# A change to a kernel

A Trainium2 kernel in raw Bass. Each change is traced through the code before it is run; then its result is given, and at the end why.

## The reference

~~~python
import numpy as np
import jax
import jax.numpy as jnp
def _softmax(x, axis=-1):
    return jax.nn.softmax(x, axis=axis)
def _gelu(x):
    return jax.nn.gelu(x, approximate=True)
def _silu(x):
    return jax.nn.silu(x)
def _sigmoid(x):
    return jax.nn.sigmoid(x)
def _layernorm(x, axis=-1, eps=1e-05):
    m = jnp.mean(x, axis=axis, keepdims=True)
    v = jnp.var(x, axis=axis, keepdims=True)
    return (x - m) / jnp.sqrt(v + eps)
def _scatter_add(tgt, idx, src, axis=0):
    return tgt.at[idx].add(src)
def _segment_sum(src, seg, n):
    return jax.ops.segment_sum(src, seg, n)
kernel_name = 'mk_macaron_d1_jaxref_r8_ae8249'
def setup_inputs(seed: int=0):
    np.random.seed(seed)
    _w = jnp.asarray
    def _L0_attn_setup():
        import jax, jax.numpy as jnp
        import numpy as np
        B, L, H, U = (4, 512, 128, 128)
        key = jax.random.key(seed)
        k0, k1, k2, k3 = jax.random.split(key, 4)
        inputs = jax.random.normal(k0, (B, L, H), dtype=jnp.float32)
        W_rkv = jax.random.normal(k1, (H, 3 * U), dtype=jnp.float32) / np.sqrt(H)
        b_rkv = jnp.zeros((3 * U,), dtype=jnp.float32)
        W_o = jax.random.normal(k2, (U, H), dtype=jnp.float32) / np.sqrt(U)
        b_o = jnp.zeros((H,), dtype=jnp.float32)
        r_min, r_max = (0.9, 0.999)
        u = jax.random.uniform(k3, (U,), dtype=jnp.float32)
        nu_log = jnp.log(-0.5 * jnp.log(u * (r_max ** 2 - r_min ** 2) + r_min ** 2))
        gamma_log = jnp.zeros((U,), dtype=jnp.float32)
        return {'inputs': inputs, 'W_rkv': W_rkv, 'b_rkv': b_rkv, 'W_o': W_o, 'b_o': b_o, 'nu_log': nu_log, 'gamma_log': gamma_log}
    _L0_attn_in = _L0_attn_setup()
    def _L0_ffn_setup():
        import jax, jax.numpy as jnp
        import numpy as np
        EPS = 1e-06
        N_EXPERTS = 8
        def _rms_norm(x, scale, eps=EPS):
            mean_sq = jnp.mean(x.astype(jnp.float32) ** 2, axis=-1, keepdims=True)
            s = scale.astype(jnp.float32) * jax.lax.rsqrt(mean_sq + eps)
            return x * s.astype(x.dtype)
        def _dist2(x, y):
            nx = jnp.sum(x ** 2, axis=-1)[..., :, None]
            ny = jnp.sum(y ** 2, axis=-1)[..., None, :]
            return nx + ny - 2.0 * (x @ y.T)
        key = jax.random.key(seed)
        ks = jax.random.split(key, 5)
        dim, hidden, E = (128, 256, N_EXPERTS)
        x = jax.random.normal(ks[0], (4, 256, dim), dtype=jnp.float32)
        scale = jnp.ones((dim,), dtype=jnp.float32)
        centroids = jax.random.normal(ks[1], (E, dim), dtype=jnp.float32)
        up_w = jax.random.normal(ks[2], (E, dim, hidden * 2), dtype=jnp.float32) * dim ** (-0.5)
        down_w = jax.random.normal(ks[3], (E, hidden, dim), dtype=jnp.float32) * hidden ** (-0.5)
        return {'x': x, 'scale': scale, 'centroids': centroids, 'up_w': up_w, 'down_w': down_w}
    _L0_ffn_in = _L0_ffn_setup()
    _d = {'L0_attn_inputs': _L0_attn_in['inputs'], 'L0_attn_W_rkv': _L0_attn_in['W_rkv'], 'L0_attn_b_rkv': _L0_attn_in['b_rkv'], 'L0_attn_W_o': _L0_attn_in['W_o'], 'L0_attn_b_o': _L0_attn_in['b_o'], 'L0_attn_nu_log': _L0_attn_in['nu_log'], 'L0_attn_gamma_log': _L0_attn_in['gamma_log'], 'L0_ffn_scale': _L0_ffn_in['scale'], 'L0_ffn_centroids': _L0_ffn_in['centroids'], 'L0_ffn_up_w': _L0_ffn_in['up_w'], 'L0_ffn_down_w': _L0_ffn_in['down_w']}
    _x0 = _d['L0_attn_inputs']
    _d['L0_attn_inputs'] = jax.random.normal(jax.random.fold_in(jax.random.key(seed), 1), (8, 512, 128), dtype=_x0.dtype)
    del _x0
    return _d
def reference(L0_attn_inputs, L0_attn_W_rkv, L0_attn_b_rkv, L0_attn_W_o, L0_attn_b_o, L0_attn_nu_log, L0_attn_gamma_log, L0_ffn_scale, L0_ffn_centroids, L0_ffn_up_w, L0_ffn_down_w):
    def _L0_attn_ref(inputs, W_rkv, b_rkv, W_o, b_o, nu_log, gamma_log):
        import jax, jax.numpy as jnp
        import numpy as np
        B, L, H, U = (4, 512, 128, 128)
        rkv = jnp.einsum('blh,hu->blu', inputs, W_rkv) + b_rkv
        r, k, v = jnp.split(rkv, 3, axis=-1)
        r = jax.nn.sigmoid(r)
        k = jnp.exp(k)
        kv = k * v
        u = jnp.concatenate([kv, k], axis=-1)
        nu = jnp.exp(jnp.concatenate([nu_log, nu_log]))
        gamma = jnp.exp(nu_log + gamma_log) - 1.0
        lam = jnp.exp(-nu)
        a = jnp.broadcast_to(lam, u.shape)
        def combine(c1, c2):
            a1, x1 = c1
            a2, x2 = c2
            return (a1 * a2, x1 * a2 + x2)
        _, y = jax.lax.associative_scan(combine, (a, u), axis=1)
        u1, u2 = jnp.split(y, 2, axis=-1)
        x = (u1 + gamma * kv) / (u2 + gamma * k + 1e-06) * r
        return jnp.einsum('blu,uh->blh', x, W_o) + b_o
    def _L0_ffn_ref(x, scale, centroids, up_w, down_w):
        import jax, jax.numpy as jnp
        import numpy as np
        EPS = 1e-06
        N_EXPERTS = 8
        def _rms_norm(x, scale, eps=EPS):
            mean_sq = jnp.mean(x.astype(jnp.float32) ** 2, axis=-1, keepdims=True)
            s = scale.astype(jnp.float32) * jax.lax.rsqrt(mean_sq + eps)
            return x * s.astype(x.dtype)
        def _dist2(x, y):
            nx = jnp.sum(x ** 2, axis=-1)[..., :, None]
            ny = jnp.sum(y ** 2, axis=-1)[..., None, :]
            return nx + ny - 2.0 * (x @ y.T)
        skip = x
        xn = _rms_norm(x, scale)
        ids = jnp.argmin(_dist2(xn, centroids), axis=-1)
        out = jnp.zeros_like(x)
        for e in range(N_EXPERTS):
            h = jnp.einsum('bsd,dh->bsh', xn, up_w[e])
            a, g = jnp.split(h, 2, axis=-1)
            y = jnp.einsum('bsh,hd->bsd', a * jax.nn.silu(g), down_w[e])
            out = jnp.where((ids == e)[..., None], y, out)
        return out + skip
    x = L0_attn_inputs
    x = x + 0.5 * _L0_ffn_ref(_layernorm(x, axis=-1), L0_ffn_scale, L0_ffn_centroids, L0_ffn_up_w, L0_ffn_down_w)
    x = x + _L0_attn_ref(_layernorm(x, axis=-1), L0_attn_W_rkv, L0_attn_b_rkv, L0_attn_W_o, L0_attn_b_o, L0_attn_nu_log, L0_attn_gamma_log)
    x = x + 0.5 * _L0_ffn_ref(_layernorm(x, axis=-1), L0_ffn_scale, L0_ffn_centroids, L0_ffn_up_w, L0_ffn_down_w)
    return x
_drawn_inputs = setup_inputs
def setup_inputs(seed=0):
    import zlib
    import numpy as np
    out = dict(_drawn_inputs(seed))
    spreads = {'L0_attn_b_rkv': (0.0, 0.1),
     'L0_attn_b_o': (0.0, 0.1),
     'L0_attn_gamma_log': (0.0, 2.0),
     'L0_ffn_scale': (1.0, 0.2)}
    factors = {}
    for name, (base, spread) in spreads.items():
        noise = np.random.default_rng([zlib.crc32(name.encode()), seed]).standard_normal(out[name].shape)
        drawn = base * np.exp(spread * noise) if base else spread * noise
        out[name] = jnp.asarray(drawn.astype(out[name].dtype))
    for name, factor in factors.items():
        out[name] = (out[name] * factor).astype(out[name].dtype)
    return out
~~~

## The kernel

This version passes the check below. Parts that the changes do not touch are left out, as marked.

~~~python
import concourse.bass as bass
import numpy as np
from concourse import mybir
from contextlib import ExitStack
F32 = mybir.dt.float32
F32R = mybir.dt.float32r
BF16 = mybir.dt.bfloat16
I32 = mybir.dt.int32
U8 = mybir.dt.uint8
ALU = mybir.AluOpType
ACT = mybir.ActivationFunctionType
AX = mybir.AxisListType
P = 128
B, L, D = 8, 512, 128
E, HID = 8, 256
TOKENS = B * L
TILES = TOKENS // P
BT = L // P
SLOT_TILES = TILES + E - 1
FFNS = 2
LN_EPS, RMS_EPS, DEN_EPS = 1e-5, 1e-6, 1e-6
ROUND = 1.5 * 2.0 ** 23
GATHER_BUFS = 4
DVE_SUMS = 2
XT_BUFS = 3
HT_BUFS = 4
Y_AHEAD = 2
DOWN_LAG = 4
HID_BUFS = 3
OUT_GROUP = 3
OUT_BUFS = 2 * OUT_GROUP
OUT_GROUPS = SLOT_TILES // OUT_GROUP
X_GROUPS = 4
X_TILES = TILES // X_GROUPS
DEPTH = 4
ROW_GROUPS = 2
ROW_TILES = TILES // ROW_GROUPS
ROW_BATCHES = B // ROW_GROUPS
UP_CHUNKS = 4
UP_CHUNK = E * 2 * HID // UP_CHUNKS
ROW_W = 144
ALPHA, BETA, TOKEN = D, D + 1, D + 2
GROUPS2 = ((0, 2), (2, 4), (4, 6), (6, 8))
LOAD_TILES = 3
LOADS = SLOT_TILES // LOAD_TILES
REGION = TILES + 1
EMPTY = E * REGION
ROW_BYTES = 4 * ROW_W
TILE_BYTES = P * ROW_BYTES
def sure(batches):
    return -(-max(0, batches * L - E * (P - 1)) // P)
FIRST_LIST = sure(GROUPS2[2][1])
class Counter:
    def __init__(self, engine, sem):
        self.engine, self.sem, self.n = engine, sem, 0
    def mark(self, instruction):
        instruction.then_inc(self.sem, 1)
        self.n += 1
        return self.n
    def after(self, n):
        self.engine.wait_ge(self.sem, n)
def macaron(nc, x_in, w_rkv, b_rkv, w_o, b_o, nu_log, gamma_log, ffn_scale, centroids, up_w, down_w, out):
    xn_dram = nc.dram_tensor("xn_scratch", (TOKENS, D), F32, kind="Internal").ap()
    slot_dram = nc.dram_tensor("slot_scratch", ((EMPTY + 1) * P, ROW_W), F32, kind="Internal").ap()
    y_dram = nc.dram_tensor("y_scratch", (SLOT_TILES * P, D), F32, kind="Internal").ap()
    x_tiles = x_in.rearrange("b (t p) d -> p (b t) d", p=P)
    out_rows = out.rearrange("b l d -> (b l) d")
    xn_tiles = xn_dram.rearrange("(t p) d -> p t d", p=P)
    slot_tiles = slot_dram.rearrange("(t p) w -> p t w", p=P)
    slot_bytes = slot_dram.bitcast(U8).rearrange("r w -> (r w)")
    y_tiles = y_dram.rearrange("(t p) d -> p t d", p=P)
    with ExitStack() as ctx:
        def sb(name, shape, dt=F32):
            return ctx.enter_context(nc.sbuf_tensor(name, shape, dt))
        def pb(name):
            return ctx.enter_context(nc.psum_tensor(name, [P, 512], F32))
        def sem(name):
            return ctx.enter_context(nc.semaphore(name))
        x_xn = sb("x_xn", [P, 2 * TILES * D])
        x = x_xn[:, 0:TILES * D].rearrange("p (t d) -> p t d", d=D)
        xn = x_xn[:, TILES * D:2 * TILES * D].rearrange("p (t d) -> p t d", d=D)
        slot_rows2 = x_xn[:, 0:SLOT_TILES * ROW_W].rearrange("p (t w) -> p t w", w=ROW_W)
        rows_mem = sb("rows_mem", [P, TILES * ROW_W])
        rows_out = rows_mem[:, :].rearrange("p (t w) -> p t w", w=ROW_W)
        route_mem = rows_mem[:, :].bitcast(BF16)
        slot_w, tile_w = TILES * P, SLOT_TILES * TILES
        in_slot = route_mem[:, 0:slot_w].rearrange("p (g s t) -> p g s t", g=X_GROUPS, t=X_TILES)
        in_tile = route_mem[:, slot_w:slot_w + tile_w].rearrange("p (s t) -> p s t", t=TILES)
        tok_id = route_mem[:, slot_w + tile_w:slot_w + 3 * tile_w].rearrange("p (s t) -> p s t", t=TILES)
        empty_row = sb("empty_row", [P, ROW_W])
        out_rows2 = rows_mem[:, :].rearrange("p (n d) -> p n d", d=D)
        out_rest = x_xn[:, SLOT_TILES * ROW_W:SLOT_TILES * ROW_W + 3 * D].rearrange("p (n d) -> p n d", d=D)
        up_raw = sb("up_raw", [P, E, 2 * HID])
        down_raw = sb("down_raw", [P, E, 2, D])
        up_hi = sb("up_hi", [P, E * 2 * HID], F32R)
        up_lo = sb("up_lo", [P, E * 2 * HID], F32R)
        down_half = sb("down_half", [P, E * 2 * D])
        wrkv = sb("wrkv", [D, 3 * P])
        wo = sb("wo", [P, D])
        den_eps = sb("den_eps", [P, 1])
        bo_row = sb("bo_row", [1, BT * D])
        bo_hi = sb("bo_hi", [1, BT * D], F32R)
        bo_lo = sb("bo_lo", [1, BT * D], F32R)
        ones_r = sb("ones_r", [1, P], F32R)
        cent = sb("cent", [E, D])
        cent_t = sb("cent_t", [D, E])
        cent_sq = sb("cent_sq", [D, E])
        cent_two = sb("cent_two", [D, E])
        cent_rhs = sb("cent_rhs", [D, E])
        cnorm = sb("cnorm", [P, E])
        cols = sb("cols", [P, 8])
        nu_c, gam_c, scale_c, br_c, bk_c, bv_c = (cols[:, i:i + 1] for i in range(6))
        lam = sb("lam", [P, 1])
        gamma = sb("gamma", [P, 1])
        neg_br = sb("neg_br", [P, 1])
        col_tmp = sb("col_tmp", [P, 2])
        lam_row = sb("lam_row", [P, L])
        ident = sb("ident", [P, P])
        ones_f = sb("ones_f", [P, TILES * E])
        ones_b = sb("ones_b", [P, P], BF16)
        not_before = sb("not_before", [P, P], BF16)
        iota_slot = sb("iota_slot", [P, P, X_TILES], BF16)
        iota_tile = sb("iota_tile", [P, SLOT_TILES, TILES], BF16)
        iota_tok_tile = sb("iota_tok_tile", [P, TILES], BF16)
        iota_j = sb("iota_j", [P, 1])
        n_groups = len(GROUPS2)
        n_levels = n_groups + 1
        n_segs = n_levels * E
        offset = sb("offset", [P, n_levels + 1, E])
        full = sb("full", [P, n_levels + 1, E])
        n_new = sb("n_new", [P, n_levels, E])
        seg_start = sb("seg_start", [P, n_segs + 1])
        seg_tile = sb("seg_tile", [P, n_segs + 1])
        seg_step = sb("seg_step", [P, n_segs + 1])
        started = sb("started", [P, n_segs + 1])
        tile_sum = sb("tile_sum", [P, 2])
        tile_id = sb("tile_id", [P, 2], I32)
        tile_b = sb("tile_b", [P, 2])
        tile_q = sb("tile_q", [P, 2])
        pad_row = sb("pad_row", [P, E], I32)
# ... lines 141 to 147 left out
        def row_stats(name, kinds, n):
            return {"n": n, "kinds": kinds, "stats": sb(f"{name}_stats", [P, kinds, n, 6]),
                    **{k: sb(f"{name}_{k}", [P, kinds, n]) for k in ("mean", "diff", "var")},
                    **{k: sb(f"{name}_{k}", [P, kinds + 1, n]) for k in ("arg", "log", "tmp", "val", "bias")}}
# ... lines 152 to 183 left out
        def slot_rows(f, j):
            return slot_rows2[:, j, 0:D] if f else gathered[:, j % GATHER_BUFS, :]
        def out_buf(j):
            full = TILES * ROW_W // D
            return out_rows2[:, j, :] if j < full else out_rest[:, j - full, :]
# ... lines 189 to 196 left out
        u_k = up_raw[:, 6:8, :]
        num = sb("num", [P, 2, L])
        den = sb("den", [P, L])
        den_r = sb("den_r", [P, 2, L])
        att_mem = down_raw[:, :, :, :].rearrange("p e c d -> p (e c d)").rearrange("p (i k l) -> p i k l", i=2, k=2)
        inv, gate_t = att_mem[:, 0, :, :], att_mem[:, 1, :, :]
        tr = [pb(f"tr{i}") for i in range(2)]
        up_ps = [pb(f"up_ps{i}") for i in range(2)]
# ... lines 205 to 289 left out
        inv_ready = sem("inv_ready")
        gate_ready = sem("gate_ready")
        att_done = sem("att_done")
        x1_ready = sem("x1_ready")
        x2_ready = sem("x2_ready")
        out_stored = sem("out_stored")
        def xn_written(engine, f, b):
            if f == 0:
                engine.wait_ge(xn_act_ready, b + 1)
                engine.wait_ge(xn_pool_ready, b + 1)
            else:
                engine.wait_ge(xn_act_ready, B + b + 1)
        def tile_here(engine, f, j):
            if f:
                engine.wait_ge(slots_loaded[j // LOAD_TILES], 16 * LOAD_TILES)
            else:
                engine.wait_ge(tile_gathered[j % GATHER_BUFS], 16 * (j // GATHER_BUFS + 1))
# ... lines 307 to 334 left out
            def pad_tiles():
                sp.wait_ge(listed, 2)
                for e in range(E):
                    first = nc.values_load(pad_row[0:1, e:e + 1], engines=(mybir.EngineType.SP,), min_val=0,
                                           max_val=(EMPTY - 1) * TILE_BYTES,
                                           skip_runtime_bounds_check_because="a row in or just behind the tiles of an expert")
                    sp.dma_start(slot_bytes[bass.ds(first, TILE_BYTES)].rearrange("(p w) -> p w", p=P),
                                 empty_row[:, :].bitcast(U8)).then_inc(padded, 16)
            def load_tile(k):
                late = int(k >= FIRST_LIST)
                for g, (b0, b1) in enumerate(GROUPS2):
                    if k == (sure(b0) if g else 0):
                        sp.wait_ge(scattered[g], 16 * BT * (b1 - b0))
                if k == sure(B):
                    sp.wait_ge(padded, 16 * E)
                    sp.wait_ge(prefilled, 16)
                over, had = (min(B, ((n * ROW_W - 1) // L + 1) if n else 0) for n in (k + 1, k))
                if over > had:
                    xn_written(sp, 1, over - 1)
                    sp.wait_ge(xn_transposed, B + over)
                first = nc.values_load(tile_id[k:k + 1, late:late + 1], engines=(mybir.EngineType.SP,), min_val=0,
                                       max_val=EMPTY * TILE_BYTES, skip_runtime_bounds_check_because="cut at the empty tile")
                sp.dma_start(slot_rows2[:, k, :].bitcast(U8),
                             slot_bytes[bass.ds(first, TILE_BYTES)].rearrange("(p w) -> p w", p=P)
                             ).then_inc(slots_loaded[k // LOAD_TILES], 16)
            sp.wait_ge(listed, 1)
            for k in range(SLOT_TILES):
                if k == FIRST_LIST:
                    pad_tiles()
                load_tile(k)
            sp.wait_ge(out_stored, 16 * SLOT_TILES)
        @block.gpsimd
        def _(pool):
            step = Counter(pool, const_made)
            step.mark(pool.memset(ident[:, :], 0.0))
            step.mark(pool.memset(ones_b[:, :], 1.0))
            step.mark(pool.memset(ones_f[:, :], 1.0))
            step.mark(pool.memset(not_before[:, :], -1.0))
            made = step.mark(pool.memset(within[:, :, :], 1.0))
            step.after(made)
            step.mark(pool.affine_select(out=ident[:, :], in_=ident[:, :], compare_op=ALU.not_equal, fill=1.0,
                                         base=0, pattern=[[-1, P]], channel_multiplier=1))
            step.mark(pool.affine_select(out=not_before[:, :], in_=not_before[:, :], compare_op=ALU.is_ge, fill=0.0,
                                         base=0, pattern=[[-1, P]], channel_multiplier=1))
            step.mark(pool.memset(within[:, :, 0:1], 0.0))
            low = dict(allow_small_or_imprecise_dtypes=True)
            step.mark(pool.iota(iota_slot[:, :, :], [[1, P], [0, X_TILES]], base=0, channel_multiplier=0, **low))
            step.mark(pool.iota(iota_tile[:, :, :], [[1, SLOT_TILES], [0, TILES]], base=0, channel_multiplier=0, **low))
            step.mark(pool.iota(iota_part[:, :], [[0, 1]], base=1, channel_multiplier=1, **low))
            step.mark(pool.iota(iota_tok_tile[:, :], [[P, TILES]], base=0, channel_multiplier=0, **low))
            step.mark(pool.iota(rank_code[:, :, :], [[-1, E], [0, TILES]], base=E, channel_multiplier=0, **low))
            step.mark(pool.iota(iota_j[:, :], [[0, 1]], base=0, channel_multiplier=1, **low))
            step.mark(pool.iota(offset[:, 0, :], [[REGION * P, E]], base=0, channel_multiplier=0, **low))
            step.after(step.mark(pool.memset(empty_row[:, :], 0.0)))
            pool.memset(empty_row[:, TOKEN:TOKEN + 1].bitcast(I32), TOKENS).then_inc(rows_filled, 1)
            for b in range(B):
                g, i0 = b // ROW_BATCHES, BT * (b % ROW_BATCHES)
                pool.wait_ge(rows_ready, g + 1)
                r = first_rows[g]
                for i in range(2, BT):
                    last = pool.tensor_scalar(xn[:, BT * b + i, :], x[:, BT * b + i, :], r["val"][:, 1, i0 + i:i0 + i + 1],
                                              r["bias"][:, 1, i0 + i:i0 + i + 1], ALU.mult, ALU.add)
                last.then_inc(xn_pool_ready, 1)
            def gather_x(j):
                pool.indirect_dma_start(gathered[:, j % GATHER_BUFS, :], None, xn_dram,
                                        bass.IndirectOffsetOnAxis(ap=src_tok[:, j:j + 1], axis=0)
                                        ).then_inc(tile_gathered[j % GATHER_BUFS], 16)
            def scatter_rows(b):
                g = [b0 <= b < b1 for b0, b1 in GROUPS2].index(True)
                pool.wait_ge(pos2_ready, g + 1)
                xn_written(pool, 1, b)
                pool.wait_ge(ab_ready, 2 * (b + 1))
                for t in range(BT * b, BT * (b + 1)):
                    pool.indirect_dma_start(slot_dram, bass.IndirectOffsetOnAxis(ap=pos2[:, t:t + 1], axis=0),
                                            rows_out[:, t, :], None).then_inc(scattered[g], 16)
            def gather_y(t):
                pool.indirect_dma_start(xn[:, t, :], None, y_dram,
                                        bass.IndirectOffsetOnAxis(ap=pos_i[:, t:t + 1], axis=0)
                                        ).then_inc(y_gathered[t // BT], 16)
            def scatter_out(j):
                pool.wait_ge(y_ready, SLOT_TILES + j + 1)
                token = slot_rows2[:, j, TOKEN:TOKEN + 1].bitcast(I32)
                pool.indirect_dma_start(out_rows, bass.IndirectOffsetOnAxis(ap=token, axis=0),
                                        out_buf(j), None, bounds_check=TOKENS - 1,
                                        oob_is_err=False).then_inc(out_stored, 16)
            def denominator(b):
                pool.wait_ge(u_k_ready, b + 1)
                pool.wait_ge(ex_ready, b + 1)
                step.after(step.mark(pool.tensor_tensor(den[:, :], u_k[:, b % 2, :], gk[:, b % 2, :], ALU.add)))
                if b >= 2:
                    pool.wait_ge(inv_ready, b - 1)
                pool.tensor_tensor(den_r[:, b % 2, :], den[:, :], ex_r1[:, b % 2, :], ALU.mult).then_inc(den_ready, 1)
            def gated(b):
                if b < DVE_SUMS:
                    pool.wait_ge(num_ready, b + 1)
                else:
                    pool.wait_ge(gkv_ready, b - DVE_SUMS + 1)
                    pool.wait_ge(u_kv_ready, b + 1)
                    step.after(step.mark(pool.tensor_tensor(num[:, b % 2, :], num[:, b % 2, :], u_kv[:, b % 2, :], ALU.add)))
                pool.wait_ge(inv_ready, b + 1)
                if b >= 2:
                    pool.wait_ge(att_done, b - 1)
                pool.tensor_tensor(gate_t[:, b % 2, :], num[:, b % 2, :], inv[:, b % 2, :], ALU.mult).then_inc(gate_ready, 1)
            pool.wait_ge(route_ready, 1)
            pool.wait_ge(xn_stored, 16 * B)
            for j in range(SLOT_TILES):
                if j >= GATHER_BUFS:
                    pool.wait_ge(xt_transposed, j - GATHER_BUFS + 1)
                gather_x(j)
            pool.memset(rows_out[:, :, TOKEN + 1:ROW_W], 0.0).then_inc(tokens_filled, 1)
            pool.iota(rows_out[:, :, TOKEN:TOKEN + 1].bitcast(I32), [[P, TILES]], base=0, channel_multiplier=1).then_inc(tokens_filled, 1)
            for s in range(2):
                pool.wait_ge(y_stored[s], 16 * sum(1 for g in range(OUT_GROUPS) if g % 2 == s))
            for t in range(Y_AHEAD * BT):
                gather_y(t)
            for i in range(B + 2):
                if 2 <= i < B + 2:
                    denominator(i - 2)
                if i + Y_AHEAD < B:
                    for t in range(BT * (i + Y_AHEAD), BT * (i + Y_AHEAD + 1)):
                        gather_y(t)
                if i == 7:
                    pool.wait_ge(tokens_filled, 2)
                    scatter_rows(0)
                if i in (8, 9):
                    scatter_rows(i - 7)
                if 2 <= i < B + 2:
                    gated(i - 2)
            for b in range(3, B):
                scatter_rows(b)
            for j in range(SLOT_TILES):
                tile_here(pool, 1, j)
                scatter_out(j)
        @block.scalar
        def _(act):
            step = Counter(act, act_step)
            act.preload_act_table_set("natural_log_exp_and_others")
            def columns():
                act.wait_ge(cols_loaded, 16 * 5)
                a = step.mark(nc.scalar.activation(col_tmp[:, 0:1], nu_c, ACT.Exp))
                nc.scalar.activation(col_tmp[:, 1:2], nu_c, ACT.Exp, bias=gam_c).then_inc(act_setup, 1)
                step.after(a)
                nc.scalar.activation(lam[:, :], col_tmp[:, 0:1], ACT.Exp, scale=-1.0).then_inc(act_setup, 1)
                nc.scalar.mul(neg_br[:, :], br_c, -1.0).then_inc(act_setup, 1)
            def transposed_copy(f, b):
                n = B * f + b
                act.wait_ge(xn_transposed, n + 1)
                if n >= 2:
                    act.wait_ge(scored, n - 1)
                nc.scalar.copy(xn_t[:, n % 2, :], (tr[1] if f else tr[n % 2])[:, :]).then_inc(xn_t_ready, 1)
            def base(t):
                b = t // BT
                xn_written(act, 0, b)
                last = nc.scalar.activation(x[:, t, :], x[:, t, :], ACT.Identity,
                                            bias=base_b[:, t:t + 1], scale=base_s[:, t:t + 1])
                if t % BT == BT - 1:
                    last.then_inc(base_ready, 1)
            def base_rows(j):
                tile_here(act, 1, j)
                g = min(len(GROUPS2) - 1, ((j + 1) * D - 1) // (BT * ROW_W) // 2)
                act.wait_ge(scattered[g], 16 * BT * (GROUPS2[g][1] - GROUPS2[g][0]))
                row = slot_rows2[:, j, :]
                nc.scalar.activation(out_buf(j), row[:, 0:D], ACT.Identity, bias=row[:, BETA:BETA + 1],
                                     scale=row[:, ALPHA:ALPHA + 1]).then_inc(base2_ready, 1)
            def token_parts():
                act.wait_ge(in_tile_ready, 1)
                nc.scalar.activation(tok_id[:, SLOT_TILES:2 * SLOT_TILES, :], in_tile[:, :, :], ACT.Copy,
                                     scale=iota_part[:, :]).then_inc(tok_part_ready, 1)
            def seed(n, r):
                act.wait_ge(args_ready, n + 1)
                step.after(step.mark(nc.scalar.activation(r["log"][:, :, :], r["arg"][:, :, :], ACT.Ln)))
                nc.scalar.activation(r["val"][:, :, :], r["log"][:, :, :], ACT.Exp, scale=-0.5).then_inc(seed_ready, 1)
            def experts(f):
                def x_hi(j):
                    n = SLOT_TILES * f + j
                    act.wait_ge(xt_transposed, n + 1)
                    if n >= XT_BUFS:
                        act.wait_ge(up_done, n - XT_BUFS + 1)
                    nc.scalar.activation(xt_hi[:, n % XT_BUFS, :], tr[n % 2][:, 0:P], ACT.Copy,
                                         scale=scale_c).then_inc(xt_hi_ready, 1)
                def gate(j):
                    n = SLOT_TILES * f + j
                    act.wait_ge(up_done, n + 1)
                    if n >= 2:
                        act.wait_ge(hid_ready, n - 1)
                    nc.scalar.activation(silu[:, n % 2, :], up_ps[n % 2][:, HID:2 * HID], ACT.Silu).then_inc(silu_ready, 1)
                def h_copy(j):
                    n = SLOT_TILES * f + j
                    act.wait_ge(ht_transposed, n + 1)
                    if n >= HT_BUFS:
                        act.wait_ge(down_done, n - HT_BUFS + 1)
                    nc.scalar.copy(ht[:, n % HT_BUFS, :], ht_ps[n % 2][:, 0:2 * P]).then_inc(ht_ready, 1)
# ... lines 527 to 539 left out
            def normalise_first(b):
                g, i0 = b // ROW_BATCHES, BT * (b % ROW_BATCHES)
                act.wait_ge(rows_ready, g + 1)
                r = first_rows[g]
                for i in range(2):
                    last = nc.scalar.activation(xn[:, BT * b + i, :], x[:, BT * b + i, :], ACT.Identity,
                                                bias=r["bias"][:, 1, i0 + i:i0 + i + 1], scale=r["val"][:, 1, i0 + i:i0 + i + 1])
                last.then_inc(xn_act_ready, 1)
            def up_high(c):
                if c == 0:
                    act.wait_ge(up_loaded, 16)
                at = slice(UP_CHUNK * c, UP_CHUNK * (c + 1))
                nc.scalar.copy(up_hi[:, at], up_flat[:, at]).then_inc(up_hi_ready, 1)
# ... lines 553 to 581 left out
            def keys(b):
                act.wait_ge(rkv_done, 3 * b + 1)
                if b >= 2:
                    act.wait_ge(kv_ready, b - 1)
                    act.wait_ge(u_k_ready, b - 1)
                    act.wait_ge(den_ready, b - 1)
                nc.scalar.activation(ex_k[:, b % 2, :], k_ps[:, :], ACT.Exp, bias=bk_c).then_inc(ex_k_ready, 1)
                act.wait_ge(rkv_done, 3 * b + 3)
                if b >= 1:
                    act.wait_ge(ex_ready, b)
                nc.scalar.activation(ex_r[:, :], r_ps[:, :], ACT.Exp, bias=neg_br[:, :], scale=-1.0).then_inc(rk_read, 1)
            def keys_rest(b):
                act.wait_ge(ex_k_ready, b + 1)
                nc.scalar.activation(gk[:, b % 2, :], ex_k[:, b % 2, :], ACT.Identity, bias=den_eps[:, :], scale=gamma[:, :])
                act.wait_ge(rk_read, b + 1)
                nc.scalar.activation(ex_r1[:, b % 2, :], ex_r[:, :], ACT.Identity, bias=1.0).then_inc(ex_ready, 1)
            def normalise(i):
                if i < B:
                    r = rows[i % 2]
                    act.wait_ge(rows_ready, ROW_GROUPS + i + 1)
                    if i >= 2:
                        act.wait_ge(xa_transposed, i - 1)
                    for t in range(BT):
                        last = nc.scalar.activation(xa[:, i % 2, t, :], x[:, BT * i + t, :], ACT.Identity,
                                                    bias=r["bias"][:, 0, t:t + 1], scale=r["val"][:, 0, t:t + 1])
                    last.then_inc(xa_ready, 1)
            def gamma_kv(b):
                act.wait_ge(kv_ready, b + 1)
                if b >= 2:
                    act.wait_ge(gate_ready, b - 1)
                nc.scalar.activation(num[:, b % 2, :], kv[:, :], ACT.Copy, scale=gamma[:, :]).then_inc(gkv_ready, 1)
            def normalise_ffn(i):
                if DEPTH <= i < DEPTH + B:
                    r = rows[i % 2]
                    act.wait_ge(rows_ready, ROW_GROUPS + i + 1)
                    b = i - DEPTH
                    for t in range(BT):
                        last = nc.scalar.activation(rows_out[:, BT * b + t, 0:D], x[:, BT * b + t, :], ACT.Identity,
                                                    bias=r["bias"][:, 2, t:t + 1], scale=r["val"][:, 2, t:t + 1])
                    last.then_inc(xn_act_ready, 1)
# ... lines 622 to 643 left out
        def _(dve):
            step = Counter(dve, dve_step)
            v = nc.vector
            def row_moments(r, k, i, t):
                return v.bn_stats(r["stats"][:, k, i, :], x[:, t, :])
            def rows_1(r, after):
                s = r["stats"]
                if after is not None:
                    step.after(after)
                step.mark(v.tensor_tensor(r["mean"][:, :, :], s[:, :, :, 1], s[:, :, :, 4], ALU.add))
                step.mark(v.tensor_tensor(r["diff"][:, :, :], s[:, :, :, 1], s[:, :, :, 4], ALU.subtract))
                return step.mark(v.tensor_tensor(r["var"][:, :, :], s[:, :, :, 2], s[:, :, :, 5], ALU.add))
            def rows_2(r, after):
                step.after(after)
                step.mark(v.tensor_scalar(r["mean"][:, :, :], r["mean"][:, :, :], 0.5, None, ALU.mult))
                return step.mark(v.scalar_tensor_tensor(r["diff"][:, :, :], r["diff"][:, :, :], 0.25, r["diff"][:, :, :],
                                                        ALU.mult, ALU.mult))
            def rows_3(r, after):
                step.after(after)
                return step.mark(v.scalar_tensor_tensor(r["var"][:, :, :], r["var"][:, :, :], 1.0 / D, r["diff"][:, :, :],
                                                        ALU.mult, ALU.add))
            def rows_4(r, after):
                step.after(after)
                return step.mark(v.tensor_scalar(r["arg"][:, 0:r["kinds"], :], r["var"][:, :, :], LN_EPS, None, ALU.add))
            def rows_5(r, after):
                k = r["kinds"]
                step.after(after)
                v.scalar_tensor_tensor(r["arg"][:, k, :], r["arg"][:, k - 1, :], RMS_EPS, r["var"][:, k - 1, :],
                                       ALU.mult, ALU.add).then_inc(args_ready, 1)
            def rows_6(n, r):
                dve.wait_ge(seed_ready, n + 1)
                return step.mark(v.tensor_tensor(r["tmp"][:, :, :], r["val"][:, :, :], r["val"][:, :, :], ALU.mult))
            def rows_7(r, after):
                step.after(after)
                return step.mark(v.scalar_tensor_tensor(r["tmp"][:, :, :], r["tmp"][:, :, :], -0.5, r["arg"][:, :, :],
                                                        ALU.mult, ALU.mult))
            def rows_8(r, after):
                step.after(after)
                return step.mark(v.scalar_tensor_tensor(r["val"][:, :, :], r["tmp"][:, :, :], 1.5, r["val"][:, :, :],
                                                        ALU.add, ALU.mult))
            def rows_9(r, t0, after):
                k, n = r["kinds"], r["n"]
                step.after(after)
                if k > 1:
                    step.mark(v.scalar_tensor_tensor(r["bias"][:, 0, :], r["mean"][:, 0, :], -1.0, r["val"][:, 0, :],
                                                     ALU.mult, ALU.mult))
                if k > 1 and t0 is not None:
                    step.mark(v.tensor_scalar(alpha_a[:, :], r["val"][:, 1, :], 0.5, 1.0, ALU.mult, ALU.add))
                    ab = step.mark(v.tensor_tensor(alpha_b[:, :], r["arg"][:, 2, :], r["val"][:, 2, :], ALU.mult))
                    v.tensor_copy(rows_out[:, t0:t0 + n, BETA:BETA + 1], r["mean"][:, 1, :].unsqueeze(2)).then_inc(ab_ready, 1)
                elif t0 is not None:
                    step.mark(v.tensor_scalar(base_s[:, t0:t0 + n], r["val"][:, k - 1, :], 0.5, 1.0, ALU.mult, ALU.add))
                    step.mark(v.scalar_tensor_tensor(base_b[:, t0:t0 + n], r["mean"][:, k - 1, :], -0.5,
                                                     r["val"][:, k - 1, :], ALU.mult, ALU.mult))
                v.scalar_tensor_tensor(r["bias"][:, k, :], r["mean"][:, k - 1, :], -1.0, r["val"][:, k, :],
                                       ALU.mult, ALU.mult).then_inc(rows_ready, 1)
                if k > 1 and t0 is not None:
                    step.after(ab)
                    v.tensor_tensor(rows_out[:, t0:t0 + n, ALPHA:ALPHA + 1], alpha_a[:, :].unsqueeze(2),
                                    alpha_b[:, :].unsqueeze(2), ALU.mult).then_inc(ab_ready, 1)
            by_token = "p e t -> p t e"
            def choose(f, b0, b1):
                t0, n = BT * b0, BT * (b1 - b0)
                here = (slice(None), slice(None), slice(t0, t0 + n))
                near = best[:, t0:t0 + n]
                wide = near.unsqueeze(1).to_broadcast([P, E, n])
# ... lines 710 to 733 left out
            def first_room():
                step.mark(v.memset(seg_start[:, 0:1], 0.0))
                step.after(step.mark(v.memset(seg_step[:, n_segs:n_segs + 1], float(2 * EMPTY))))
# ... lines 737 to 752 left out
            def list_tiles(late):
# ... lines 754 to 756 left out
                if late:
                    step.mark(v.tensor_scalar(pad_row[:, :], offset[:, n_groups, :], float(ROW_BYTES), None, ALU.mult))
                    step.after(step.mark(v.tensor_scalar(offset[:, n_levels, :], offset[:, n_groups, :], float(P - 1), None, ALU.add)))
                f0 = g0 + 1 if late else g0
                new = slice(f0, g1 + 1)
# ... lines 762 to 781 left out
                step.after(step.mark(v.tensor_scalar(tile_b[:, col], tile_sum[:, col], iota_j[:, :], float(EMPTY), ALU.add, ALU.min)))
                v.tensor_scalar(tile_id[:, col], tile_b[:, col], float(TILE_BYTES), None, ALU.mult).then_inc(listed, 1)
                step.after(step.mark(v.tensor_scalar(tile_q[:, col], tile_sum[:, col], iota_j[:, :], float(EMPTY - 1), ALU.add, ALU.min)))
                step.after(step.mark(v.tensor_scalar(tile_q[:, col], tile_q[:, col], 1.0 / REGION, -(REGION - 1) / (2 * REGION),
                                                     ALU.mult, ALU.add)))
                v.tensor_scalar(exp2_i[:, col], tile_q[:, col], ROUND, ROUND, ALU.add, ALU.subtract).then_inc(experts_ready, 1)
            def up_low(c):
                dve.wait_ge(up_hi_ready, c + 1)
                at = slice(UP_CHUNK * c, UP_CHUNK * (c + 1))
                v.tensor_tensor(up_lo[:, at], up_flat[:, at], up_hi[:, at].bitcast(F32), ALU.subtract).then_inc(up_lo_ready, 1)
            def route(f):
# ... lines 793 to 837 left out
                step.after(step.mark(v.tensor_reduce(exp_f[:, :], past[:, :, :], axis=AX.X, op=ALU.add)))
                v.tensor_scalar(exp_i[:, :], exp_f[:, :], float(E - 1), None, ALU.min).then_inc(experts_ready, 1)
            def experts(f):
                def x_lo(j):
                    n = SLOT_TILES * f + j
                    dve.wait_ge(xt_hi_ready, n + 1)
                    v.scalar_tensor_tensor(xt_lo[:, n % XT_BUFS, :], tr[n % 2][:, 0:P], scale_c,
                                           xt_hi[:, n % XT_BUFS, :].bitcast(F32), ALU.mult, ALU.subtract
                                           ).then_inc(xt_lo_ready, 1)
                def hidden(j):
                    n = SLOT_TILES * f + j
                    dve.wait_ge(silu_ready, n + 1)
                    if n >= HID_BUFS:
                        dve.wait_ge(ht_transposed, n - HID_BUFS + 1)
                    v.tensor_tensor(hid[:, n % HID_BUFS, :], up_ps[n % 2][:, 0:HID], silu[:, n % 2, :], ALU.mult).then_inc(hid_ready, 1)
                def y_copy(j):
                    n = SLOT_TILES * f + j
                    dve.wait_ge(down_done, n + 1)
                    if f == 1:
                        dve.wait_ge(base2_ready, j + 1)
                        v.tensor_tensor(out_buf(j), y_ps[n % 2][:, 0:D], out_buf(j), ALU.add).then_inc(y_ready, 1)
                        return
                    g = j // OUT_GROUP
                    if j % OUT_GROUP == 0 and g >= 2:
                        dve.wait_ge(y_stored[g % 2], 16 * (g // 2))
                    s = OUT_GROUP * (g % 2) + j % OUT_GROUP
                    v.tensor_copy(y_out[:, s, :], y_ps[n % 2][:, 0:D]).then_inc(y_ready, 1)
# ... lines 865 to 876 left out
            def set_up():
                dve.wait_ge(pe_setup, 1)
                v.tensor_copy(cent_t[:, :], rank_ps[:, 0:E]).then_inc(cent_made, 1)
                dve.wait_ge(cent_made, 1)
                dve.wait_ge(cent_loaded, 16 * 2)
                v.tensor_scalar(cent_two[:, :], cent_t[:, :], scale_c, 2.0, ALU.mult, ALU.mult).then_inc(cent_scaled, 1)
            def centre():
                dve.wait_ge(pe_setup, 2)
                dve.wait_ge(cent_scaled, 1)
                v.scalar_tensor_tensor(cent_rhs[:, :], rank_ps[:, 2 * E:3 * E], -1.0 / D, cent_two[:, :],
                                       ALU.mult, ALU.add).then_inc(dve_setup, 1)
                step.mark(v.tensor_copy(cnorm[:, :], rank_ps[:, E:2 * E]))
            def decay_row():
                dve.wait_ge(act_setup, 3)
                step.mark(v.tensor_scalar(gamma[:, :], col_tmp[:, 1:2], -1.0, None, ALU.add))
                step.mark(v.tensor_scalar(lam_row[:, 0:TILES * E], ones_f[:, :], lam[:, :], None, ALU.mult))
                step.mark(v.tensor_scalar(lam_row[:, TILES * E:L], ones_f[:, 0:L - TILES * E], lam[:, :], None, ALU.mult))
            def first_moments(g, i):
                t = ROW_TILES * g + i
                if t % BT == 0:
                    dve.wait_ge(x_loaded[t // BT], 16)
                return row_moments(first_rows[g], 0, i, t)
# ... lines 899 to 928 left out
                def next_moments(n):
                    if g + 1 < ROW_GROUPS:
                        for _ in range(n):
                            ahead.append(step.mark(first_moments(g + 1, len(ahead))))
# ... lines 933 to 953 left out
            def attention_moments(b, tiles):
                if tiles[0] == 0:
                    rows_b = slice(L * b, L * (b + 1))
                    dve.wait_ge(y_gathered[b], 16 * BT)
                    dve.wait_ge(base_ready, b + 1)
                    v.tensor_tensor(xv[:, rows_b], xv[:, rows_b], yv[:, rows_b], ALU.add).then_inc(x1_ready, 1)
                    dve.wait_ge(x1_ready, b + 1)
                for t in tiles:
                    moments.mark(row_moments(rows[b % 2], 0, t, BT * b + t))
            for i in range(B + DEPTH):
                r = rows[i % 2]
                s = i - 2 if 2 <= i < B + 2 else None
                o = i - 3 if 3 <= i < B + 3 else None
                if i == 0:
                    attention_moments(0, range(BT))
                between = [t for t in range(BT)] if 3 <= i < B - 1 else []
                def next_moment():
                    if between:
                        attention_moments(i + 1, [between.pop(0)])
                if s is not None:
                    k = ex_k[:, s % 2, :]
                    dve.wait_ge(ex_k_ready, s + 1)
# ... lines 976 to 978 left out
                moments.after(moments.n)
                a = rows_1(r, None)
                if s is not None:
                    dve.wait_ge(rkv_done, 3 * s + 2)
                    if s > DVE_SUMS:
                        dve.wait_ge(gkv_ready, s - DVE_SUMS)
                    v.scalar_tensor_tensor(kv[:, :], v_ps[s % 2][:, :], bv_c, k, ALU.add, ALU.mult).then_inc(kv_ready, 1)
                a = rows_2(r, a)
                if s is not None:
                    dve.wait_ge(kv_ready, s + 1)
                    if s >= 2:
                        dve.wait_ge(gate_ready, s - 1)
                    v.tensor_tensor_scan(u_kv[:, s % 2, :], lam_row[:, :], kv[:, :], 0.0, ALU.mult, ALU.add).then_inc(u_kv_ready, 1)
                a = rows_3(r, a)
                next_moment()
                a = rows_4(r, a)
                next_moment()
                if s is not None and s < DVE_SUMS:
                    dve.wait_ge(u_kv_ready, s + 1)
                    if s >= 2:
                        dve.wait_ge(gate_ready, s - 1)
                    v.scalar_tensor_tensor(num[:, s % 2, :], kv[:, :], gamma[:, :], u_kv[:, s % 2, :],
                                           ALU.mult, ALU.add).then_inc(num_ready, 1)
                rows_5(r, a)
                if i in (6, 8, 10):
                    place((i - 6) // 2)
                if i == 10:
                    list_tiles(False)
                if o is not None:
                    xb = xv[:, L * o:L * (o + 1)]
                    dve.wait_ge(att_done, o + 1)
                    dve.wait_ge(xa_ready, o + 1)
                    v.tensor_tensor(xb, xb, att_ps[:, :], ALU.add).then_inc(x2_ready, 1)
                a = rows_6(ROW_GROUPS + i, r)
                if o is not None:
                    nxt = rows[(i + 1) % 2]
                    dve.wait_ge(x2_ready, o + 1)
# ... lines 1016 to 1020 left out
                next_moment()
                rows_9(r, BT * (i - DEPTH) if i >= DEPTH else None, a)
                if s is not None:
                    if s >= 2:
                        dve.wait_ge(gate_ready, s - 1)
                    dve.wait_ge(den_ready, s + 1)
                    v.reciprocal(inv[:, s % 2, :], den_r[:, s % 2, :]).then_inc(inv_ready, 1)
                if i < 3:
                    attention_moments(i + 1, range(BT))
# ... lines 1030 to 1039 left out
        def _(pe):
# ... lines 1041 to 1044 left out
            def warm_up(bank, n):
                for _ in range(n):
                    mm(bank[:, :], ones_b[:, :], iota_slot[:, 0:L // X_TILES, :], start=True, stop=True)
            def xn_transpose(f, b):
                n = B * f + b
                if f:
                    pe.wait_ge(x2_ready, b + 1)
                    pe.wait_ge(xn_t_ready, n)
                else:
                    pe.wait_ge(x_loaded[b], 16)
                    if n >= 2:
                        pe.wait_ge(xn_t_ready, n - 1)
                for t in range(BT):
                    last = nc.tensor.transpose((tr[1] if f else tr[n % 2])[:, t * P:(t + 1) * P], x[:, BT * b + t, :], ident[:, :])
                last.then_inc(xn_transposed, 1)
# ... lines 1060 to 1073 left out
            def ranks(f):
                hot = onehot[:, :, :].rearrange("p e t -> p (e t)")
                pe.wait_ge(onehot_ready, f + 1)
                mm(rank_ps[:, 0:TILES * E], not_before[:, :], hot, start=True, stop=True)
                mm(rank_ps[:, TILES * E:2 * TILES * E], ones_b[:, :], hot, start=True, stop=True).then_inc(ranks_ready, 1)
                pe.wait_ge(tok_part_ready, f + 1)
                for t in range(TILES):
                    if t % X_TILES == 0:
                        pe.wait_ge(in_slot_ready, X_GROUPS * f + t // X_TILES + 1)
                    last = mm(tr[0][:, 0:2 * SLOT_TILES], in_slot[:, t // X_TILES, :, t % X_TILES], tok_id[:, :, t],
                              start=t == 0, stop=t == TILES - 1)
                last.then_inc(src_summed, 1)
# ... lines 1086 to 1101 left out
            def load_expert(f, j):
                return nc.values_load(exp2_i[j:j + 1, int(j >= FIRST_LIST):int(j >= FIRST_LIST) + 1] if f else exp_i[0:1, j:j + 1], engines=(mybir.EngineType.PE,), min_val=0, max_val=E - 1,
                                      skip_runtime_bounds_check_because="a count of experts, cut at the last one")
            def experts(f):
                expert = {}
                def x_t(j):
                    n = SLOT_TILES * f + j
                    tile_here(pe, f, j)
                    if n >= 2:
                        pe.wait_ge(xt_lo_ready, n - 1)
                    nc.tensor.transpose(tr[n % 2][:, 0:P], slot_rows(f, j), ident[:, :]).then_inc(xt_transposed, 1)
# ... lines 1113 to 1126 left out
                def h_t(j):
                    n = SLOT_TILES * f + j
                    pe.wait_ge(hid_ready, n + 1)
                    if n >= 2:
                        pe.wait_ge(ht_ready, n - 1)
                    if f and j < 2:
                        pe.wait_ge(ranks2_read, 4)
                    for c in range(2):
                        last = nc.tensor.transpose(ht_ps[n % 2][:, c * P:(c + 1) * P], hid[:, n % HID_BUFS, c * P:(c + 1) * P],
                                                   ident[:, :])
                    last.then_inc(ht_transposed, 1)
                def down(j):
                    n = SLOT_TILES * f + j
                    pe.wait_ge(ht_ready, n + 1)
                    if n >= 2:
                        pe.wait_ge(y_ready, n - 1)
                    for c in range(2):
                        at = bass.ds(expert[j] * (2 * D) + c * D, D)
                        last = mm(y_ps[n % 2][:, 0:D], ht[:, n % HT_BUFS, c * P:(c + 1) * P], down_half[:, at],
                                  start=c == 0, stop=c == 1)
                    last.then_inc(down_done, 1)
# ... lines 1148 to 1181 left out
            def xa_transpose(b):
                pe.wait_ge(xa_ready, b + 1)
                if b >= 1:
                    pe.wait_ge(xa_t_ready, b)
                for t in range(BT):
                    last = nc.tensor.transpose(tr[0][:, t * P:(t + 1) * P], xa[:, b % 2, t, :], ident[:, :])
                last.then_inc(xa_transposed, 1)
            def project(b):
                pe.wait_ge(xa_t_ready, b + 1)
                if b >= 1:
                    pe.wait_ge(rk_read, b)
                if b >= 2:
                    pe.wait_ge(kv_ready, b - 1)
                for i, bank in ((1, k_ps), (2, v_ps[b % 2]), (0, r_ps)):
                    mm(bank[:, :], wrkv[:, i * P:(i + 1) * P], xa_t[:, b % 2, :], start=True, stop=True).then_inc(rkv_done, 1)
            def att_out(b):
                if b >= 1:
                    pe.wait_ge(x2_ready, b)
                mm(att_ps[:, :], ones_r[:, :], bo_hi[:, :], start=True, stop=False)
                mm(att_ps[:, :], ones_r[:, :], bo_lo[:, :], start=False, stop=False)
                pe.wait_ge(gate_ready, b + 1)
                for t in range(BT):
                    last = mm(att_ps[:, t * D:(t + 1) * D], gate_t[:, b % 2, t * P:(t + 1) * P], wo[:, :], start=False, stop=t == BT - 1)
                last.then_inc(att_done, 1)
            pe.wait_ge(attw_loaded, 16 * (2 + BT))
# ... lines 1207 to 1225 left out
_INS = ['L0_attn_inputs', 'L0_attn_W_rkv', 'L0_attn_b_rkv', 'L0_attn_W_o', 'L0_attn_b_o', 'L0_attn_nu_log',
        'L0_attn_gamma_log', 'L0_ffn_scale', 'L0_ffn_centroids', 'L0_ffn_up_w', 'L0_ffn_down_w']
def kernel(**inputs):
# ... lines 1229 to 1232 left out
    for name in _INS:
        a = np.ascontiguousarray(inputs[name])
        arrays[f"in_{name}"] = a
        args.append(nc.dram_tensor(f"in_{name}", a.shape, mybir.dt.from_np(a.dtype), kind="ExternalInput").ap())
    out = nc.dram_tensor("out", (B, L, D), F32, kind="ExternalOutput").ap()
# ... lines 1238 to 1241 left out
~~~

## The check

Each version is built for the chip and then run in the instruction-level simulator with its race detector on. The run must end, and the outputs must be finite and agree with the reference within bounds. A version can fail by a data race, a semaphore race, a deadlock, NaN or inf, wrong values, a read of memory that it has not written, or a refusal by the build. The simulator fills memory that was never written with NaN and refuses most reads of bytes that still belong to an earlier tile.

## Change 1, to the kernel above

~~~diff
--- before.py
+++ after.py
@@ -434,7 +434,7 @@
                 pool.wait_ge(inv_ready, b + 1)
                 if b >= 2:
                     pool.wait_ge(att_done, b - 1)
-                pool.tensor_tensor(gate_t[:, b % 2, :], num[:, b % 2, :], inv[:, b % 2, :], ALU.mult).then_inc(gate_ready, 1)
+                pool.tensor_tensor(gate_t[:, b % 2, :], num[:, b % 2, :], inv[:, b % 2, :], ALU.pow).then_inc(gate_ready, 1)
             pool.wait_ge(route_ready, 1)
             pool.wait_ge(xn_stored, 16 * B)
             for j in range(SLOT_TILES):
~~~

### Trace

1. There is one hunk, in `gated(b)` on the gpsimd queue. `ALU.mult` becomes `ALU.pow` in the instruction that writes `gate_t[:, b % 2, :]` from `num[:, b % 2, :]` and `inv[:, b % 2, :]`. The tiles, shape [128, 512], slots b % 2, the semaphore `gate_ready` and its increment of 1 all stay.

2. Could the ordering have moved? For b = 0, pool waits `num_ready` >= 1 (0 < DVE_SUMS = 2), then `inv_ready` >= 1, then writes slot 0 and makes `gate_ready` 1. For b = 2, it waits `gkv_ready` >= 1 and `u_kv_ready` >= 3, adds `u_kv[:, 0, :]` into `num[:, 0, :]` and waits for its own step, then `inv_ready` >= 3 and `att_done` >= 1 before slot 0 is rewritten. For b = 7, the counts are 6, 8, 8 and 6, and `gate_ready` ends at 8. The later `gate_ready` waits in `gamma_kv`, the dve loop and `att_out` see the same numbers. Reads and writes cover the same bytes, so no race, semaphore fault or deadlock is created.

3. Are the operands legal? `num` is an SBUF tile of its own, while `inv` and `gate_t` are `att_mem[:, 0]` and `att_mem[:, 1]`, views of `down_raw`, also SBUF. All three are F32 with 128 partitions, and none is PSUM, which the Trainium skill's GPSIMD page says this engine cannot reach. Whether this engine's two-tensor form accepts `pow` the Trainium skill does not say. No printed line bars it, but a build refusal remains possible.

4. What does the reference need here? It computes `(u1 + gamma * kv) / (u2 + gamma * k + 1e-06) * r`. In the kernel, `den_r` is the denominator times `1 + exp(-r)`, `inv` is its reciprocal, and the product of `num` and `inv` is that expression. A power is a different function, so the result is at least wrong. Remaining question: is it finite?

5. Sign of the base. `kv` is `(v_ps + bv_c) * k`, with `k` from `ACT.Exp`, so positive. `v_ps` is a projection of the layer-normalised row by `wrkv`, whose entries are normal draws over sqrt(128), so v is about a unit normal of either sign. At l = 0 the scan starts from 0.0, so `u_kv` equals `kv`, and `num = kv + gamma * kv = kv * (1 + gamma)`. Gamma is `exp(nu_log + gamma_log) - 1`, hence 1 + gamma is positive. The sign of `num[:, 0, 0]` is therefore the sign of v: about 64 of the 128 channels are negative at the first token of batch 0. Later tokens sum signed terms and remain signed as well.

6. Sign and value of the exponent. The denominator at l = 0 is `k * (1 + gamma)` plus `den_eps`, positive; later `u_k` is at least k, and gamma exceeds -1, so it stays positive. The factor `1 + exp(-r)` exceeds 1. Thus `inv` is a positive real, fractional in practically every element. A negative base raised to a positive non-integer exponent has no real value, and in floating point gives NaN. Only an implementation that takes the magnitude of the base would stay finite, and the Trainium skill does not describe one.

7. Does the NaN reach an output? In `att_out(0)`, `gate_t[:, 0, t * P:(t + 1) * P]` is the stationary operand against `wo`. The contraction runs over the 128 channels on the partitions, so a token with even one NaN channel has a NaN in all 128 columns of its row of `att_ps`. With about half the channels negative, practically every token is hit. The dve then adds `att_ps` into `xb` and signals `x2_ready`, so the residual x is NaN.

8. What follows downstream? The second normalisation, scores and routing read that x; positions used by `scatter_rows` could then be poor as well. The deciding lines of `place` and `choose` are left out, so no out-of-bounds claim is made. In any case the NaN already exists in `gate_t` during b = 0, before `scatter_rows(0)` at i = 7.

9. Weighing: synchronisation and bytes are unchanged. The value fault is certain on every schedule, since signed `num` meets fractional `inv`, and it begins at batch 0. NaN ranks first; a build refusal of `pow` on this engine comes second, and finite wrong values third if the power were evaluated on magnitudes. The forecast is NaN on the way to the output.

Verdict before the run: it produces NaN or inf (chance of passing: 1 in 100).

### Result

The version produced NaN or inf.

~~~text
NonfiniteError: down_raw has 7831 nan elements, 47.796630859375%
~~~

## Trying a fix

Steps 5 to 7 found it: `down_raw` holds `gate_t` (step 3), and 7831 elements at 47.796630859375% make a total of 16384, one 128 by 128 block such as `att_out` reads. The repair must give power a positive base, `den_r`, exponent -1, then multiply by `num`.

~~~diff
--- before.py
+++ after.py
@@ -435,5 +435,6 @@
                 if b >= 2:
                     pool.wait_ge(att_done, b - 1)
-                pool.tensor_tensor(gate_t[:, b % 2, :], num[:, b % 2, :], inv[:, b % 2, :], ALU.pow).then_inc(gate_ready, 1)
+                step.after(step.mark(pool.tensor_scalar(gate_t[:, b % 2, :], den_r[:, b % 2, :], -1.0, None, ALU.pow)))
+                pool.tensor_tensor(gate_t[:, b % 2, :], num[:, b % 2, :], gate_t[:, b % 2, :], ALU.mult).then_inc(gate_ready, 1)
             pool.wait_ge(route_ready, 1)
             pool.wait_ge(xn_stored, 16 * B)
~~~

The base `den_r` is positive, so its power of -1 is the finite reciprocal and the product is the required gate. `inv_ready` follows `den_ready`, and the wait on `att_done` precedes both writes of `gate_t`. New risks are a refusal of the scalar power on this engine, and the longer life of `den_r`: its slot is rewritten two batches later, after `att_done` has likely reached dve and then `u_k_ready`. Both look small. Chance of passing: 85 in 100.

The patched version was refused by the build.

~~~text
AssertionError: tensor_scalar on nc.gpsimd: op0=pow and op1=bypass must each be one of bypass, add, subtract, mult, max, min, is_equal, is_gt, is_ge, is_le, is_lt, the Pool engine's TENSOR_SCALAR op set (neuron-cc: NCC_IXCG966 "Instruction engine check failed (Pool)"; a bit-vector op pair is a Vector-engine-only form there, NCC_IBIR766). not_equal and the bit-vector ops run on nc.vector.tensor_scalar; divide, pow, mod and abs_max on neither engine's tensor_scalar
  line 1239, in kernel: macaron(nc, *args, out)
  line 366, in macaron: @block.gpsimd
  line 463, in _: gated(i - 2)
  line 437, in gated: step.after(step.mark(pool.tensor_scalar(gate_t[:, b % 2, :], den_r[:, b % 2, :], -1.0, None, ALU.pow)))
~~~

### A second try, on top of the first

The NaN's cause stands, but the first patch fell short: the build refused its form, so the run never reached a value. The message says `tensor_scalar` on `nc.gpsimd` has op0=pow and op1=bypass, and that pow is in neither engine's `tensor_scalar`. The refused call is the new one in `gated`. The two-tensor form with `ALU.pow` from change 1 got past the build and ran to the NaN check. So -1 has to reach the power as a tensor. `gate_t[:, b % 2, :]` is free once `att_done` has been waited for: fill it with -1.0, raise `den_r` to it in place, then multiply by `num`, with a wait on `step` between. This needs no memory and leaves the power in `gated`, where a power on dve would meet the same refusal as a scalar.

~~~diff
--- before.py
+++ after.py
@@ -435,5 +435,6 @@
                 if b >= 2:
                     pool.wait_ge(att_done, b - 1)
-                step.after(step.mark(pool.tensor_scalar(gate_t[:, b % 2, :], den_r[:, b % 2, :], -1.0, None, ALU.pow)))
+                step.after(step.mark(pool.memset(gate_t[:, b % 2, :], -1.0)))
+                step.after(step.mark(pool.tensor_tensor(gate_t[:, b % 2, :], den_r[:, b % 2, :], gate_t[:, b % 2, :], ALU.pow)))
                 pool.tensor_tensor(gate_t[:, b % 2, :], num[:, b % 2, :], gate_t[:, b % 2, :], ALU.mult).then_inc(gate_ready, 1)
             pool.wait_ge(route_ready, 1)
~~~

The two-tensor power is the form that was already built, and a positive `den_r` to -1 is finite and equals `inv`, so the product is the reference's quotient. Each in-place pass waits for the previous one through `step`. The remaining risks are the longer read of `den_r`, ordered by `att_done` and likely `u_k_ready` before its rewrite, and rounding that shifts a near tie in the second routing. Neither weighs much. Chance of passing: 87 in 100.

The patched version passed the check.

The pass bears out the cause and the two-tensor power; the patched version was not run on a chip. It cures the fault, but no printed instruction reads `inv` now, and two passes are added. "must give power a positive base" holds only if a power stays: `ALU.mult` on `num` and `inv` suffices. "once `att_done` has been waited for" holds from b = 2. What raises `u_k_ready` is left out, but the reuse of `den_r` needs neither it nor `att_done`: `step.after` holds Pool until the power that reads `den_r` has finished, and the rewrite in `denominator` comes later on the same queue.

## Why change 1 failed

A real power of a negative base exists only for suitable rational exponents, and floating point gives NaN for a non-integer one. The product, defined for either sign, protected this line before; the reference's `/ (...) * r` asks for it. The refused try adds a rule: `pow` belongs to neither engine's `tensor_scalar`. On a chip (not run) change 1 would be wrong too, because a power is not the product; whether NaN appears there is not shown.

The trace in hindsight. The forecast was right, by the right cause. Steps 5 and 6 decided it, and the NaN share fits "about half the channels negative". The counts in step 2 recompute: for b = 7 the waits are 6, 8, 8 and 6.

The runs settle step 3's doubt: the build accepts `pow` on Pool with two tensors and refuses it with a scalar. The simulator does not take the magnitude of the base. The claim in step 6 that `u_k` stays at least k rests on a scan whose lines are left out, as are those that fill `den_eps`; the pass of the patched version, which raises `den_r` to -1, is consistent with it. The spread in step 7 to `xb` was not shown: the run reported `down_raw`.

To carry over. When an ALU operation is swapped while tiles and semaphores stay, work out the sign and range of each operand from its producers and test the new operation's domain, then compare it with the reference formula. Check too that the engine takes the operation in that instruction's form.
